# A change to a kernel

A Trainium2 kernel in raw Bass. Each change is traced through the code before it is run; then its result is given, and at the end why.

## The inputs

From the reference program:

~~~python
kernel_name = 'mk_recurrent_d2_jaxref_r8_2ba5a2'
~~~

The reference program's inputs, by name, type and shape:

~~~text
L0_attn_x: float32 [2, 1024, 128]
L0_attn_Wq: float32 [128, 128]
L0_attn_bq: float32 [128]
L0_attn_Wk: float32 [128, 128]
L0_attn_bk: float32 [128]
L0_attn_Wv: float32 [128, 128]
L0_attn_bv: float32 [128]
L0_attn_Wp: float32 [128, 128]
L0_attn_bp: float32 [128]
L0_attn_bias_table: float32 [249, 16]
L0_attn_temperature: float32 [1]
L0_ffn_router_w: float32 [8, 128]
L0_ffn_expert_bias: float32 [8]
L0_ffn_w1: float32 [8, 256, 128]
L0_ffn_w3: float32 [8, 256, 128]
L0_ffn_w2: float32 [8, 128, 256]
L0_ffn_sw1: float32 [2, 256, 128]
L0_ffn_sw3: float32 [2, 256, 128]
L0_ffn_sw2: float32 [2, 128, 256]
L1_attn_W_Q: float32 [128, 128]
L1_attn_W_K: float32 [128, 128]
L1_attn_W_V: float32 [128, 128]
L1_attn_W_O: float32 [128, 128]
L1_ffn_ln1_w: float32 [128]
L1_ffn_ln1_b: float32 [128]
L1_ffn_ln2_w: float32 [128]
L1_ffn_ln2_b: float32 [128]
L1_ffn_smha_sim: float32 [128, 8]
L1_ffn_smha_gates: float32 [8]
L1_ffn_q_proj: float32 [8, 128, 128]
L1_ffn_k_proj: float32 [8, 128, 128]
L1_ffn_v_proj: float32 [8, 128, 128]
L1_ffn_o_proj: float32 [8, 128, 128]
L1_ffn_moe_sim: float32 [128, 8]
L1_ffn_moe_gates: float32 [8]
L1_ffn_w1: float32 [8, 128, 128]
L1_ffn_w2: float32 [8, 128, 128]
~~~

## The kernel

This version passes the check below. Parts that the changes do not touch are left out, as marked.

~~~python
import math
from contextlib import ExitStack
import concourse.bass as bass
from concourse import mybir
F32 = mybir.dt.float32
BF16 = mybir.dt.bfloat16
F32R = mybir.dt.float32r
ALU = mybir.AluOpType
ACT = mybir.ActivationFunctionType
AX = mybir.AxisListType
P = 128
C = 128
BATCH, SEQ = 2, 1024
TOK = BATCH * SEQ
NT = TOK // P
NC = TOK // 512
HEADS, HD = 16, 8
HG = 4
NG = HEADS // HG
GROUPS = BATCH * NG
KT = SEQ // P
PARTS = 3
PAIRS = HG // 2
HALVES = 2 * GROUPS
ROWS = 6 * HD
TROWS = ROWS + PARTS
Q_ROWS = ((0, 0, 3), (1, 3, 2), (2, 5, 1))
K_ROWS = ((0, 3), (3, 2), (5, 1))
RING = 4
# ... lines 30 to 32 left out
DREV = 384
# ... lines 34 to 52 left out
def s_units(layer, H):
    h = H % 2
    out = []
    for q in ((2, 3, 0, 1) if h == 0 else (4, 5, 6, 7)):
        width = SEQ if layer == 0 else (q + 1) * P
        for kh in range(2):
            w = min(512, width - 512 * kh)
            if w > 0:
                out += [("S", H, 2 * pr + hh, q, kh, w) for pr in range(PAIRS) for hh in range(2)]
# ... lines 62 to 67 left out
def s_stream(layer):
    stream, late, ends = [], [], []
    for H in range(HALVES):
        for n, what in enumerate(s_units(layer, H)):
# ... lines 72 to 75 left out
        ends.append(len(stream))
        late += [("K", H, COMBINE_AFTER), ("M", H, MAX_AFTER)]
    return stream + [(name, K) for name, K, k in late], ends
# ... lines 79 to 82 left out
def s_plan(layer):
    stream, ends = s_stream(layer)
    marks = [min(ends[H] + lead(layer, H), len(stream)) if H + 1 < HALVES else len(stream) for H in range(HALVES)]
    plan = []
    for H in range(HALVES):
        part = stream[marks[H]:marks[H + 1] if H + 1 < HALVES else len(stream)]
# ... lines 89 to 94 left out
                t_done += 512 - steps[i][1]
            here[i].append(what)
            done += cost(what)
        if layer == 1 and H == HALVES - 1:
            here[5].append(("C",))
        plan.append(here)
    return stream[:marks[0]], plan
def ring_of(layer):
    first, plan = s_plan(layer)
    place, n = {}, 0
    for what in first + [w for H in plan for step in H for w in step]:
        if what[0] != "K":
            place[what] = n
            n += 1
    return place, n
def block_net(nc, a, out):
    ctx = ExitStack()
    with ctx:
        def sb(name, shape, dt=F32):
            return ctx.enter_context(nc.sbuf_tensor(name, shape, dt))
        def sem(name):
            return ctx.enter_context(nc.semaphore(name))
        def dram(name, shape, dt):
            return nc.dram_tensor(name, shape, dt).ap()
# ... lines 119 to 125 stand in the diff
            return PS[:, n * 512 + lo:n * 512 + hi]
        xT = sb("xT", [P, TOK])
        xnT = sb("xnT", [P, TOK])
        n1T = sb("n1T", [P, TOK])
        ident = sb("ident", [P, P])
# ... lines 131 to 136 stand in the diff
        mask_qk = sb("mask_qk", [P, P], BF16)
        sum_col = sb("sum_col", [P, 32])
        prefer = sb("prefer", [P, EXP])
        wq = sb("wq", [P, 2, C])
        wk = sb("wk", [P, 2, C])
        wv = sb("wv", [P, 2, C])
        wo = sb("wo", [P, 2, NG, C])
        router = sb("router", [P, 3, 32])
        simsq = sb("simsq", [P, 2, EXP])
        cols = sb("cols", [P, 10])
        bvb = sb("bvb", [P, C])
        erow = sb("erow", [P, 3, EXP])
        small = sb("small", [P, 10, NT])
        gl = sb("gl", [P, 3, 160])
        combT = sb("combT", [P, P])
        mx = sb("mx", [P, 2, 2, 2 * 2 * 4])
        mneg = sb("mneg", [P, 2, 16])
        mrest = sb("mrest", [P, 2, 16])
        mparts = sb("mparts", [P, 2, 48], BF16)
        mrow = sb("mrow", [48, 2, P], BF16)
        sums = sb("sums", [P, 2, 16])
        rsums = sb("rsums", [P, 2, 16])
        with ExitStack() as over:
            def part(name, kib, dt=F32R):
# ... lines 161 to 163 left out
            part("below_x_lo", 8, F32)
            x_lo = part("x_lo", 8)
            part("below_e", 48, F32)
            e_hi_lo = part("e_hi_lo", 16)
            m_hi = part("m_hi", 8)
            w12_hi = part("w12_hi", 8)
            part("below_g", 4, F32)
            g_hi_lo = part("g_hi_lo", 16)
            w_hi_lo = part("w_hi_lo", 12)
            fw_lo = part("fw_lo", 24)
        arena = sb("arena", [P, 144 * 256])
        fw = sb("fw", [P, 6 * 1024])
        def at(kib, size):
            return arena[:, kib * 256:(kib + size) * 256]
        def bf(kib, size):
            return at(kib, size).bitcast(BF16)
        q_at = [4 * G for G in range(GROUPS)]
        k_at = [48, 52, 56, 60, 32, 36, 40, 44]
        Qs = [bf(k, 4).rearrange("p (r t) -> p r t", r=PAIRS) for k in q_at]
        Ks = [bf(k, 4).rearrange("p (r t) -> p r t", r=PAIRS) for k in k_at]
        ones_rows = bf(62, 2)[0:32 * PARTS, :]
        V = at(64, 8).rearrange("p (g k c) -> p g k c", g=GROUPS, k=KT)
        sT1 = at(64, 8)
        Vst = at(72, 8).rearrange("p (s k j c) -> p s k j c", s=2, k=KT, j=HG)
# ... lines 188 to 194 stand in the diff
        lrow = at(140, 2)
        q32, k32 = at(80, 8), at(88, 8)
        qsp = bf(100, 12).rearrange("p (a t) -> p a t", a=PARTS)
        ksp = bf(112, 12).rearrange("p (a t) -> p a t", a=PARTS)
        gate_tmp = at(129, 3)
        gate1_tmp = at(132, 3)
        RB = [fw[:, 0:1024].rearrange("p (s q) -> p s q", s=2), at(136, 4).rearrange("p (s q) -> p s q", s=2)]
        def gate_bufs(n):
            tmp = gate1_tmp if n == 1 else gate_tmp
            return [tmp[:, k * 128:(k + 1) * 128].rearrange("p (t e) -> p t e", e=EXP) for k in range(4)] + [
                tmp[:, 512:640].rearrange("p (e t) -> p e t", e=EXP)]
        stats = gate_tmp[:, 640:736].rearrange("p (t n) -> p t n", t=NT)
        tblr = at(124, 5)[0:HEADS, 0:REL]
        dfull = at(124, 5)[0:HEADS, 256:256 + DREV]
        dpart = at(124, 5)[0:HEADS, 640:1216].bitcast(BF16).rearrange("h (a n) -> h a n", a=PARTS)
        cwb = at(100, 16).rearrange("p (s t) -> p s t", s=2)
        fw0 = fw[:, 0:1536].rearrange("p (s n) -> p s n", s=2)
        fa = fw[:, 2048:3072].rearrange("p (s n) -> p s n", s=2)
        fg = fw[:, 3072:5120].rearrange("p (s n) -> p s n", s=4)
        x_r = [x_hi, x_lo]
        g_r = [g_hi_lo[:, 2048 * h:2048 * (h + 1)].rearrange("p (s n) -> p s n", s=4) for h in range(2)]
        w_r = w_hi_lo[:, :].rearrange("p (s h n) -> p s h n", s=2, h=2)
        fwo = fw[:, 3 * 1024:4 * 1024].rearrange("p (e c) -> p e c", e=EXP)
# ... lines 218 to 250 left out
        qk_stored = [[sem(f"qk_stored{l}{b}") for b in range(BATCH)] for l in range(2)]
        drev_ready, drev_stored = sem("drev_ready"), sem("drev_stored")
# ... lines 253 to 267 left out
        h_ld = [sem(f"h_ld{s}") for s in range(2)]
# ... lines 269 to 308 left out
        def _(sp):
# ... lines 310 to 312 left out
            first = [(dst[:, 0, :], a[name]) for dst, name in ((wq, "L0_attn_Wq"), (wk, "L0_attn_Wk"), (wv, "L0_attn_Wv"))]
            first += [(cols[:, k:k + 1], a[name].rearrange("(p a) -> p a", a=1)) for k, name in enumerate(("L0_attn_bq", "L0_attn_bk"))]
            first += [(temp, a["L0_attn_temperature"].partition_broadcast(P)), (bvb[:, :], a["L0_attn_bv"].partition_broadcast(P)),
                      (erow[:, 0, :], a["L0_ffn_expert_bias"].partition_broadcast(P))]
            assert len(first) == FIRST_LOADS
            for dst, src in first:
# ... lines 319 to 326 left out
            late += [(cols[:, k:k + 1], a[name].rearrange("(p a) -> p a", a=1)) for k, name in enumerate((
                "L0_attn_bp", "L1_ffn_ln1_w", "L1_ffn_ln1_b", "L1_ffn_ln2_w", "L1_ffn_ln2_b"), 2)]
            late += [(dst[:, 1, :], a[name]) for dst, name in ((wq, "L1_WQT"), (wk, "L1_WKT"), (wv, "L1_WVT"))]
            for l, name in enumerate(("L0_attn_Wp", "L1_WOT")):
                w_v = a[name].rearrange("(g j d) c -> j d g c", g=NG, j=HG)
                late += [(wo[32 * j:32 * j + HD, l, :, :], w_v[j]) for j in range(HG)]
            assert len(late) == LATE_LOADS
            for dst, src in late:
                sp.dma_start(dst, src).then_inc(late_in, 16)
            def store_qk(l, b):
                sp.wait_ge(split_done, 4 * l + 2 * b + 1)
                for part, row, times in Q_ROWS:
                    src = qsp[:, part, b * SEQ:(b + 1) * SEQ]
                    for n in range(times):
                        dst = bass.AP(tensor=q_dram[l].tensor, offset=(b * HEADS * ROWS + (row + n) * HD) * SEQ,
                                      ap=[[ROWS * SEQ, HEADS], [SEQ, HD], [1, SEQ]])
                        sp.dma_start(dst, src).then_inc(qk_stored[l][b], 16)
                sp.wait_ge(split_done, 4 * l + 2 * b + 2)
                for row, parts in K_ROWS:
                    for n in range(parts):
                        dst = bass.AP(tensor=k_dram[l].tensor, offset=(b * HEADS * TROWS + (row + n) * HD) * SEQ,
                                      ap=[[TROWS * SEQ, HEADS], [SEQ, HD], [1, SEQ]])
                        sp.dma_start(dst, ksp[:, n, b * SEQ:(b + 1) * SEQ]).then_inc(qk_stored[l][b], 16)
            def load_stacks(l, n):
                for hh in range(2):
                    for dr, rows, at_ in ((q_dram[l], ROWS, q_at), (k_dram[l], TROWS, k_at)):
                        src = bass.AP(tensor=dr.tensor, offset=(2 * n * HG + hh) * rows * SEQ,
                                      ap=[[SEQ, rows], [2 * rows * SEQ, 2 * PAIRS], [1, SEQ]])
                        dst = bf(at_[2 * n], 8)[64 * hh:64 * hh + rows, :].rearrange("p (r t) -> p r t", r=2 * PAIRS)
                        sp.dma_start(dst, src).then_inc(att[l][f"ld{n}"], 16)
# ... lines 357 to 365 stand in the diff
                if H:
                    sp.wait_ge(A["m_ld"], 64 * H)
                for j in range(HG):
                    row, first = 64 * (j % 2) + ROWS, 12 * (PAIRS * (j % 2) + j // 2)
                    dst = Qs[G][row:row + PARTS, j // 2, 512 * h:512 * (h + 1)].rearrange("p (q t) -> p q t", t=P)
                    sp.dma_start(dst, mrow[first:first + 12, H % 2, :]).then_inc(A["m_ld"], 16)
            def sums_out(l, H):
                sp.wait_ge(att[l]["o_ev"], H + 1)
                sp.dma_start(sums[:, H % 2, :], Osb[HD:P:32, H % 2, :].rearrange("j (c e) -> j c e", e=16))\
                    .then_inc(att[l]["sum_in"], 16)
            def sums_back(l, H):
                A = att[l]
                sp.wait_ge(A["sum_inv"], H + 1)
                sp.dma_start(sum_dram[l][H].rearrange("j (c e) -> (j c) e", e=16), rsums[:, H % 2, :]).then_inc(A["sum_out"], 16)
                sp.wait_ge(A["sum_out"], 16 * (H + 1))
                if H >= 1:
                    sp.wait_ge(A["r_done"], H)
                src = bass.AP(tensor=sum_dram[l].tensor, offset=H * HG * 512, ap=[[512, HG], [0, 32], [1, 512]])
                sp.dma_start(RB[l][:, H % 2, :], src).then_inc(A["rb_in"], 16)
            def attention_feed(l, between=None):
                A = att[l]
                max_rows(l, 0)
                for H in range(HALVES):
                    if H >= 1:
                        sums_out(l, H - 1)
                    if l == 0 and H % 2 == 1 and H // 2 + 2 < GROUPS:
                        sp.wait_ge(A["st_ps"], HG * steps_before(l, H))
                        load_bias(H // 2 + 2)
                    if l == 1 and H + 1 < HALVES:
                        max_rows(l, H + 1)
                    if H >= 1:
                        sums_back(l, H - 1)
                    if l == 0 and H + 1 < HALVES:
                        max_rows(l, H + 1)
                    if between and H == HALVES - 1:
                        between()
                sums_out(l, HALVES - 1)
                sums_back(l, HALVES - 1)
            sp.wait_ge(ones_set, 1)
            for l in range(2):
                dst = bass.AP(tensor=k_dram[l].tensor, offset=ROWS * SEQ, ap=[[TROWS * SEQ, GROUPS * HG], [SEQ, PARTS], [1, SEQ]])
                sp.dma_start(dst, ones_rows).then_inc(ones_stored, 16)
            for b in range(BATCH):
                store_qk(0, b)
# ... lines 410 to 417 stand in the diff
            for b in range(BATCH):
                sp.wait_ge(qk_stored[0][b], 16 * 12)
            sp.wait_ge(ones_stored, 16 * 2)
            comb_rows = comb_dram[0].rearrange("(e t) k -> e (t k)", e=EXP)
            def load_gate(e, slot):
                sp.dma_start(cwb[:, slot, :], comb_rows[e].partition_broadcast(P)).then_inc(f_c[slot], 16)
            load_gate(0, 1)
            def next_expert(n, slot, routed, first=False):
                sp.wait_ge(wlo_made, n + 1)
                sp.dma_start(fw0[:, slot, 0:768], a["ffn_w"][n + 2]).then_inc(f_w[slot], 16)
                if routed:
                    if not first:
                        sp.wait_ge(gw_made, n * 8)
                    load_gate(n + 1, slot)
            next_expert(0, 0, True, True)
            next_expert(1, 1, True)
            with sp.Fori(0, 2) as it:
                next_expert(it * 2 + 2, 0, True)
                next_expert(it * 2 + 3, 1, True)
            next_expert(6, 0, True)
# ... lines 438 to 444 stand in the diff
            load_bias(1)
            load_stacks(0, 3)
            attention_feed(0)
            sp.wait_ge(att[0]["r_done"], HALVES)
            sp.wait_ge(y_ev, NC)
            for n_, name in enumerate(("q_proj", "k_proj", "v_proj", "o_proj", "w1", "w2")):
                sp.dma_start(fw[:, n_ * 1024:(n_ + 1) * 1024].rearrange("p (e c) -> p e c", e=EXP),
                             a["L1_ffn_" + name].rearrange("e c h -> c e h")).then_inc(fw_in, 16)
            store_qk(1, 0)
            sp.wait_ge(qk_stored[1][0], 16 * 12)
            load_stacks(1, 0)
            load_stacks(1, 1)
            store_qk(1, 1)
            sp.wait_ge(z_ready, 12)
            sp.wait_ge(qk_stored[1][1], 16 * 12)
            load_stacks(1, 2)
            load_stacks(1, 3)
            rows = [comb_dram[n].rearrange("(e t) k -> e (t k)", e=EXP) for n in (1, 2)]
            def load_rw(n, *experts):
                for e in experts:
                    sp.dma_start(rwb[e], rows[n][e].partition_broadcast(P)).then_inc(rw_in[e], 16)
            def load_first_rw():
                sp.wait_ge(att[1]["ring_free"], place[1]["C",] + 1)
                sp.dma_start(comb_dram[1], combT[:, :]).then_inc(comb_stored, 16)
                sp.wait_ge(comb_stored, 32)
                sp.wait_ge(att[1]["st_ps"], HG * steps_before(1, 12))
                load_rw(0, 0, 1, 2, 3, 4, 5)
            attention_feed(1, load_first_rw)
            sp.wait_ge(att[1]["st_ps"], HG * steps_before(1, HALVES))
            load_rw(0, 6, 7)
            sp.wait_ge(cb_ev, 2)
            sp.dma_start(comb_dram[2], combT[:, :]).then_inc(comb_stored, 16)
            sp.wait_ge(comb_stored, 48)
            load_rw(1, *range(EXP))
            o_v = out.rearrange("b (t p) c -> p (b t) c", p=P)
            for c in range(NC):
                sp.wait_ge(fin_ev, c + 1)
                sp.dma_start(o_v[:, 4 * c:4 * c + 4, :], otok[:, 4 * c:4 * c + 4, :]).then_inc(stored, 16)
            sp.wait_ge(stored, 16 * NC)
        @block.gpsimd
        def _(pool):
            own = Chain(pool, pool_own)
            g = nc.gpsimd
            g.memset(wo[:, :, :, :], 0.0).then_inc(zero_done, 1)
            g.memset(router[:, :, :], 0.0).then_inc(zero_done, 1)
            for e in range(EXP):
# ... lines 491 to 497 stand in the diff
                    (ident, [[-1, P]], 0, 1, ALU.not_equal, 1.0),
                    (identb, [[-1, P]], 0, 1, ALU.not_equal, 1.0),
                    (flip, [[1, P]], -(P - 1), 1, ALU.not_equal, 1.0),
# ... lines 501 to 512 stand in the diff
            ins.then_inc(const_done, 1)
            def attention(l):
                A = att[l]
                pool.wait_ge(v_ev, 4 * (l + 1))
                def stage(G):
                    if G >= 2:
                        pool.wait_ge(A["av_done"], steps_before(l, 2 * (G - 1)))
                    src = V[:, G, :, :].rearrange("p k (j c) -> p k j c", j=HG)
                    g.tensor_copy(Vst[:, G % 2, :, :, 0:HD], src).then_inc(A["v_staged"], 1)
                def max_parts(H):
                    par = H % 2
                    if two_halves(l, H):
                        pool.wait_ge(A["mx_ready"], two_before(l, H))
                        src = mneg[:, par, :]
                    else:
                        pool.wait_ge(A["ring_free"], last_s(l, H))
                        src = mx[:, par, 0, :]
                    part = [mparts[:, par, :].rearrange("p (h a c) -> p h a c", h=HG, a=PARTS)[:, :, a, :] for a in range(PARTS)]
                    src = src.rearrange("p (h c) -> p h c", h=HG)
                    rest = mrest[:, par, :].rearrange("p (h c) -> p h c", h=HG)
                    own.link(g.tensor_copy(part[0], src))
                    own.link(g.tensor_tensor(rest, src, part[0], ALU.subtract))
                    own.link(g.tensor_copy(part[1], rest))
                    g.tensor_tensor(part[2], rest, part[1], ALU.subtract).then_inc(A["mp_ready"], 1)
                def normalise(H):
                    G, h = H // 2, H % 2
                    pool.wait_ge(A["rb_in"], 16 * (H + 1))
                    g.tensor_tensor(OT[:, G, 512 * h:512 * (h + 1)], Osb[:, h, :], RB[l][:, h, :], ALU.mult).then_inc(A["r_done"], 1)
                stage(0)
                max_parts(0)
                for H in range(HALVES):
                    if H % 2 == 0 and H // 2 + 1 < GROUPS:
# ... lines 545 to 555 left out
            for c in range(NC):
                part = slice(512 * c, 512 * (c + 1))
# ... lines 558 to 580 left out
            for c in range(NC):
                part = slice(512 * c, 512 * (c + 1))
# ... lines 583 to 585 left out
        def _(act):
            s = nc.scalar
            def copies(first, dst, count_from):
                for c in range(NC):
                    act.wait_ge(tr_ps, count_from + c + 1)
                    s.activation(dst(c), bank(first + c), ACT.Copy).then_inc(tr_ev, 1)
            def split_hi(l, b):
                part = slice(b * SEQ, (b + 1) * SEQ)
                for n, (src, dst) in enumerate(((q32, qsp), (k32, ksp))):
                    act.wait_ge(q_ev if n == 0 else k_ev, 4 * l + 2 * b + 2)
                    s.activation(dst[:, 0, part], src[:, part], ACT.Copy).then_inc(hi_done, 1)
                for n, (src, dst) in enumerate(((q32, qsp), (k32, ksp))):
# ... lines 598 to 606 left out
            def attention(l):
# ... lines 608 to 614 left out
                for H in range(HALVES):
                    for i, (kt, off) in enumerate(t_steps(l, H)):
# ... lines 617 to 619 left out
                        for j in range(HG):
# ... lines 621 to 640 left out
            for b in range(BATCH):
# ... lines 642 to 648 left out
            for c in range(NC):
                part = slice(512 * c, 512 * (c + 1))
# ... lines 651 to 654 left out
            def g_hi(base, u, gated):
                U = base + u
                if gated:
                    act.wait_ge(gw_made, U - 7)
                else:
                    act.wait_ge(g_made, U + 1)
                if not (isinstance(U, int) and U < 4):
                    act.wait_ge(y_done, U - 3)
# ... lines 663 to 680 left out
            for b in range(BATCH):
# ... lines 682 to 692 left out
            for b in range(BATCH):
# ... lines 694 to 706 left out
            for c in range(NC):
                act.wait_ge(att[1]["pj_ps"], c + 1)
                if c == 0:
                    act.wait_ge(att[1]["v_staged"], GROUPS)
                s.activation(sT1[:, 512 * c:512 * (c + 1)], bank(c), ACT.Copy).then_inc(att[1]["pj_ev"], 1)
            with act.Fori(0, BATCH) as b:
# ... lines 713 to 722 left out
                for qt in range(KT):
# ... lines 724 to 729 left out
                    if qt in (6, 7):
                        half = qt - 6
                        act.wait_ge(o1_ps, b * 2 + half + 1)
                        s.activation(attnT[:, bass.ds(b * SEQ + 512 * half, 512)], bank(6 + half), ACT.Copy).then_inc(o1_ev, 1)
# ... lines 734 to 745 left out
            for c in range(NC):
                part = slice(512 * c, 512 * (c + 1))
# ... lines 748 to 750 left out
            with act.Fori(0, BATCH) as b:
# ... lines 752 to 769 left out
        def _(dve):
# ... lines 771 to 792 left out
            def split_rest(l, b):
                part = slice(b * SEQ, (b + 1) * SEQ)
                for n, (src, dst) in enumerate(((q32, qsp), (k32, ksp))):
                    dve.wait_ge(hi_done, 4 * l + 2 * b + n + 1)
                    v.tensor_tensor(src[:, part], src[:, part], dst[:, 0, part], ALU.subtract).then_inc(rest_done, 1)
                for n, (src, dst) in enumerate(((q32, qsp), (k32, ksp))):
# ... lines 799 to 861 left out
            def attention(l):
                A = att[l]
                def sequence(units):
                    for what in units:
# ... lines 866 to 872 left out
                        U = place[l][what]
                        dve.wait_ge(A["ring_full"], U + 1)
                        if what[0] == "S":
                            _, H, j, q, kh, w = what
                            n = 8 * (j % 2) + 4 * (j // 2) + q % 4
                            v.reduce_max(mx[:, H % 2, kh, n:n + 1], bank(U % RING, 0, w), axis=AX.X, negate=True).then_inc(A["ring_free"], 1)
                        elif what[0] == "M":
# ... lines 880 to 882 left out
                            v.tensor_copy(mrow[:, H % 2, :], bank(U % RING, 0, P)[0:48, :]).then_inc(A["ring_free"], 1)
                        else:
                            v.tensor_copy(combT[:, :], bank(U % RING, 0, P)).then_inc(A["ring_free"], 1)
# ... lines 886 to 910 left out
            def values(l, first):
                for c in range(NC):
                    dve.wait_ge(v_ps, 4 * l + c + 1)
                    b, k0 = c // 2, 4 * (c % 2)
                    dst = V[:, b * NG:(b + 1) * NG, k0:k0 + 4, :].rearrange("p g k c -> p k g c")
                    src = bank(first + c).rearrange("p (k g c) -> p k g c", k=4, g=NG)
                    if l == 0:
                        bias = bvb[:, :].rearrange("p (g c) -> p g c", g=NG).unsqueeze(1).to_broadcast([P, 4, NG, 32])
# ... lines 919 to 921 left out
            for b in range(BATCH):
# ... lines 923 to 933 left out
            own.link(v.tensor_scalar(dfull[:, DREV - 1 - REL:DREV - 1], tblr[:, :], tblr[:, 0:1], qscale[0:HEADS, :],
                                     ALU.subtract, ALU.mult))
            own.link(v.tensor_copy(dpart[:, 0, :], dfull[:, :]))
            own.link(v.tensor_tensor(dfull[:, :], dfull[:, :], dpart[:, 0, :], ALU.subtract))
            own.link(v.tensor_copy(dpart[:, 1, :], dfull[:, :]))
            v.tensor_tensor(dpart[:, 2, :], dfull[:, :], dpart[:, 1, :], ALU.subtract).then_inc(drev_ready, 1)
            dve.wait_ge(lg_ps, 1)
            dve.wait_ge(const_done, 1)
            lg = gate_bufs(0)[0]
            own.link(v.tensor_copy(by_tile(lg[:, :, :].rearrange("p t e -> p (t e)")), logits_of(2)[:, :, :, 0:EXP]))
            own.link(v.tensor_tensor(lg[:, :, :], lg[:, :, :], per_expert(erow[:, 0, :]), ALU.add))
            gate(0)
            dve.wait_ge(gate_exp, 1)
            own.link(v.tensor_scalar(gl[:, 0, 0:2 * EXP], gl[:, 0, 0:2 * EXP], 1.0, None, ALU.add))
            own.link(v.reciprocal(erow[:, 1:3, :].rearrange("p a e -> p (a e)"), gl[:, 0, 0:2 * EXP]))
            v.tensor_tensor(simsq[:, :, :], router[:, 1:3, 0:EXP], router[:, 1:3, 0:EXP], ALU.mult).then_inc(gneg, 1)
            def g_lo(base, u):
                U = base + u
                dve.wait_ge(ghi_made, U + 1)
                v.tensor_tensor(g_r[1][:, u % 4, :], fg[:, u % 4, :], g_r[0][:, u % 4, :], ALU.subtract).then_inc(glo_made, 1)
            def ffn_units(n, n_term, base, slot, kind):
                start = n_term + base
                for u in range(8):
                    if u >= 2:
                        g_lo(start, u - 2)
                    elif not (isinstance(start, int) and start == 0):
                        g_lo(start - 8, u + 6)
                    dve.wait_ge(a_made, start + u + 1)
                    if not (isinstance(start, int) and start + u < 4):
                        dve.wait_ge(glo_made, start + u - 3)
# ... lines 964 to 970 stand in the diff
            attention(0)
            for c in range(NC):
                dve.wait_ge(att[0]["pj_ps"], c + 1)
                part = slice(512 * c, 512 * (c + 1))
                dve.wait_ge(y_ev, c + 1)
                own.link(v.scalar_tensor_tensor(n1T[:, part], bank(c), bp, n1T[:, part], ALU.add, ALU.mult))
                v.tensor_tensor(xT[:, part], xT[:, part], n1T[:, part], ALU.add).then_inc(att[0]["pj_ev"], 1)
            layer_norm(2, xtok, ztok, lambda c: dve.wait_ge(tr_ev, 8 + c + 1))
            for b in range(BATCH):
                for c in (2 * b, 2 * b + 1):
                    dve.wait_ge(q_ps, 4 + c + 1)
                    v.tensor_scalar(q32[:, 512 * c:512 * (c + 1)], bank(c), 1.0 / math.sqrt(HD), None, ALU.mult).then_inc(q_ev, 1)
                split_rest(1, b)
            values(1, 0)
            dve.wait_ge(z_ready, 8)
            layer_norm(3, ztok, zz)
            gate_raw(1)
            attention(1)
            dve.wait_ge(att[1]["pj_ev"], NC)
            with dve.Fori(0, BATCH) as b:
                own.enter(b, 16)
                tok = bass.ds(b * SEQ, SEQ)
                for e in range(EXP + 1):
# ... lines 994 to 1034 left out
                for c in range(2):
                    sl = bass.ds(b * SEQ + 512 * c, 512)
# ... lines 1037 to 1042 left out
            with dve.Fori(0, BATCH) as b:
                for u in range(2 * EXP + 2):
# ... lines 1045 to 1048 left out
                    if u < 2 * EXP:
# ... lines 1050 to 1054 left out
                        v.tensor_tensor(gg[:, u % 4, :], ga[:, u % 4, :], rwb[e][:, bass.ds(b * SEQ + 512 * c, 512)], ALU.mult).then_inc(i_g, 1)
                dve.wait_ge(i_used, b * 16 + 16)
                for c in range(2):
                    sl = bass.ds(b * SEQ + 512 * c, 512)
                    v.tensor_tensor(hsT[:, sl], bank(4 + c), hsT[:, sl], ALU.add).then_inc(moe_ev, 1)
            for c in range(NC):
                part = slice(512 * c, 512 * (c + 1))
# ... lines 1062 to 1065 left out
        def _(pe):
            def mm(out_, lhsT, rhs, start=True, stop=True):
                return nc.tensor.matmul(out_, lhsT, rhs, start=start, stop=stop)
            def split_mm(out_, w, x, start=True, stop=True):
                mm(out_, w[0], x[0], start=start, stop=False)
                mm(out_, w[0], x[1], start=False, stop=False)
                return mm(out_, w[1], x[0], start=False, stop=stop)
            def transposes(src, first, ready):
                for c in range(NC):
                    ready(c)
                    for k in range(4):
                        ins = nc.tensor.transpose(bank(first + c, P * k, P * (k + 1)), src(4 * c + k), ident[:, :])
                    ins.then_inc(tr_ps, 1)
            def project_qk(l, q_first, k_first, ready):
                for b in range(BATCH):
                    for w, first, done in ((wq, q_first, q_ps), (wk, k_first, k_ps)):
                        for c in (2 * b, 2 * b + 1):
                            ready(c)
                            mm(bank(first + c), w[:, l, :], xnT[:, 512 * c:512 * (c + 1)]).then_inc(done, 1)
            def project_v(l, first, ready):
                for c in range(NC):
                    ready(c)
                    for k in range(4):
                        t = 4 * c + k
                        ins = mm(bank(first + c, P * k, P * (k + 1)), xnT[:, t * P:(t + 1) * P], wv[:, l, :])
                    ins.then_inc(v_ps, 1)
            def comb_T(n, b_):
                pe.wait_ge(comb_ready, n + 1)
                nc.tensor.transpose(bank(b_, 0, P), gate_bufs(n)[4][:, :, :].rearrange("p e t -> p (e t)"), ident[:, :]).then_inc(cb_ps, 1)
            def gate_rows(n, srcT, b_rows, b_out):
                if n:
                    pe.wait_ge(sq_ready, n)
                sq = zz.rearrange("p t c -> p (t c)")
                for c in range(NC):
                    part = slice(512 * c, 512 * (c + 1))
                    dst = PS[32 * c:32 * (c + 1), 512 * b_rows:512 * (b_rows + 1)]
                    ins = mm(dst, router[:, n, :], srcT[:, part], stop=not n)
                    if n:
                        ins = mm(dst, sum_col[:, :], sq[:, part], start=False)
                ins.then_inc(rows_ps, 1)
                if n:
                    pe.wait_ge(gneg, 1)
                    mm(bank(5, 0, EXP), ones[:, :], simsq[:, n - 1, :])
                pe.wait_ge(rows_ev, n + 1)
                for k in range(4):
                    ins = nc.tensor.transpose(bank(b_out, P * k, P * (k + 1)), lrow[:, P * k:P * (k + 1)], ident[:, :])
# ... lines 1112 to 1121 stand in the diff
                    dst = bank(U % RING, 0, w)
                    biased = l == 0 and q < 2 and kh == 1
                    masked = l == 1 and q // 4 == kh
                    ins = mm(dst, Qs[G][row:row + ROWS, pr, q * P:(q + 1) * P], Ks[G][row:row + ROWS, pr, 512 * kh:512 * kh + w],
                             stop=not (biased or masked))
# ... lines 1127 to 1137 stand in the diff
                        return
                    U = place[l][what]
                    if what[0] == "S":
                        _, H, j, q, kh, w = what
                        if what == s_units(l, H)[0] and H % 4 == 0:
                            pe.wait_ge(A[f"ld{H // 4}"], 64)
                        if l == 0 and H % 2 == 0 and q < 2:
                            pe.wait_ge(h_ld[H // 2 % 2], 64 * (H // 4 + 1))
                    elif what[0] == "M":
                        pe.wait_ge(A["mp_ready"], what[1] + 1)
                    else:
                        pe.wait_ge(comb_ready, 2)
                    if U >= RING:
                        pe.wait_ge(A["ring_free"], U - RING + 1)
                    if what[0] == "S":
                        s_unit(U, what)
                    elif what[0] == "M":
                        mm(bank(U % RING, 0, P)[0:48, :], mparts[:, what[1] % 2, :], identb[:, :]).then_inc(A["ring_full"], 1)
                    else:
                        nc.tensor.transpose(bank(U % RING, 0, P), gate_bufs(1)[4][:, :, :].rearrange("p e t -> p (e t)"),
                                            ident[:, :]).then_inc(A["ring_full"], 1)
                def st_step(H, i, j):
                    kt, off = t_steps(l, H)[i]
                    G, h, pr, row = H // 2, H % 2, j // 2, 64 * (j % 2)
                    m = HG * (steps_before(l, H) + i) + j
                    if m >= 3:
                        pe.wait_ge(A["e_done"], m - 2)
                    w = 512 - off
                    q0 = 512 * h + off
# ... lines 1167 to 1184 stand in the diff
                    kt, off = steps[i]
                    G = H // 2
                    n = steps_before(l, H) + i
                    pe.wait_ge(A["e_done"], HG * (n + 1))
                    if i == 0:
                        pe.wait_ge(A["v_staged"], G + 1)
                        if H:
                            pe.wait_ge(A["o_ev"], H)
                    for j in range(HG):
                        ins = mm(PS[32 * j:32 * (j + 1), 7 * 512 + off:8 * 512], Vst[:, G % 2, kt, j, :],
                                 Pr[:, (HG * n + j) % 8, 0:512 - off], start=i == 0, stop=i == len(steps) - 1)
                    ins.then_inc(A["av_done"], 1)
                for what in first_units[l]:
                    ring_unit(what)
                if l == 0:
                    pe.wait_ge(y_ev, NC)
                before = None
                for H in range(HALVES):
                    pe.wait_ge(A["m_ld"], 64 * (H + 1))
                    for i in range(len(t_steps(l, H))):
                        todo = unit_plan[l][H][i]
                        n = len(todo)
                        for j in range(HG):
                            st_step(H, i, j)
                            if j == 2 and before:
                                av_step(*before)
                            for what in todo[n * j // HG:n * (j + 1) // HG]:
# ... lines 1212 to 1215 left out
                for c in range(NC):
                    pe.wait_ge(A["r_done"], (8, 8, 15, 16)[c])
                    for g in range(NG):
                        ins = mm(bank(c), wo[:, l, g, :], OT[:, (c // 2) * NG + g, 512 * (c % 2):512 * (c % 2 + 1)],
                                 start=g == 0, stop=g == NG - 1)
# ... lines 1221 to 1238 left out
            def down(start, u, slot, first, last):
                pe.wait_ge(glo_made, start + u + 1)
                w0 = 512 + 128 * (u % 2)
                split_mm(bank(4 + u // 2), [w_r[:, slot, h, w0:w0 + 128] for h in range(2)],
                         [g_r[h][:, u % 4, :] for h in range(2)], start=first and u % 2 == 0,
                         stop=last and u % 2 == 1).then_inc(y_done, 1)
# ... lines 1245 to 1278 left out
            with pe.Fori(0, BATCH) as b:
# ... lines 1280 to 1287 left out
                for c in range(2):
                    for k in range(4):
                        ins = nc.tensor.transpose(bank(6 + c, P * k, P * (k + 1)), vT[:, (4 * c + k) * P:(4 * c + k + 1) * P], ident[:, :])
                    ins.then_inc(vt_ps, 1)
                pe.wait_ge(vt_ev, b * 4 + 4)
                def scores(qt):
# ... lines 1294 to 1297 left out
                    for k0 in range(0, w, 512):
                        k1 = min(w, k0 + 512)
                        ins = mm(PS[:, lo + k0:lo + k1], qT[:, qt * P:(qt + 1) * P], kT[:, k0:k1], stop=k1 != w)
                    ins = mm(PS[:, lo + w - P:lo + w], identb[:, :], mask_qk[:, :], start=False)
                    ins.then_inc(s1_ps, 1)
                def p_transposes(qt):
# ... lines 1304 to 1306 left out
                    for k in range(qt + 1):
                        ins = nc.tensor.transpose(PS[:, 2048 + k * P:2048 + (k + 1) * P], P1[qt % 2][:, k * P:(k + 1) * P], ident[:, :])
                    ins.then_inc(pt_ps, 1)
                def values(half):
                    pe.wait_ge(pt_ev, b * KT + 4 * half + 4)
                    for kt in range(4 * half + 4):
                        off = max(0, kt - 4 * half) * P
                        ins = mm(bank(6 + half, off, 512), vtok[:, kt, :], PT[:, kt, off:512], start=kt == 0, stop=kt == 4 * half + 3)
# ... lines 1315 to 1324 left out
                for e in range(EXP):
                    pe.wait_ge(ox_made, b * EXP + e + 1)
                    for c in range(2):
                        ins = mm(bank(c), fwo[:, e, :], Xe[e % 2][:, 512 * c:512 * (c + 1)], start=e == 0, stop=e == EXP - 1)
# ... lines 1329 to 1338 left out
            with pe.Fori(0, BATCH) as b:
                for u in range(2 * EXP + LAG):
                    if u < 2 * EXP:
# ... lines 1342 to 1344 left out
                        split_mm(bank(u % 4), [w_e_hi[4][:, e, :], w_e_lo[4][:, e, :]],
                                 [n2_r[h][:, bass.ds(b * SEQ + 512 * c, 512)] for h in range(2)]).then_inc(i_ps, 1)
# ... lines 1347 to 1352 left out
            for c in range(NC):
                pe.wait_ge(fin_x, c + 1)
                for k in range(4):
                    t = 4 * c + k
                    ins = nc.tensor.transpose(bank(c, P * k, P * (k + 1)), hsT[:, t * P:(t + 1) * P], ident[:, :])
# ... lines 1358 to 1362 left out
def kernel(**inputs):
# ... lines 1364 to 1384 left out
    out = nc.dram_tensor("out_x", (BATCH, SEQ, C), F32, kind="ExternalOutput").ap()
# ... lines 1386 to 1388 left out
~~~

## The check

Each version is built for the chip and then run in the instruction-level simulator with its race detector on. The run must end, and the outputs must be finite and agree with the reference within bounds. A version can fail by a data race, a semaphore race, a deadlock, NaN or inf, wrong values, a read of memory that it has not written, or a refusal by the build. The simulator fills memory that was never written with NaN and refuses most reads of bytes that still belong to an earlier tile.

## Change 1, to the kernel above

~~~diff
--- before.py
+++ after.py
@@ -119,7 +119,7 @@
         q_dram = [dram(f"q_dram{l}", (GROUPS * HG, ROWS, SEQ), BF16) for l in range(2)]
         k_dram = [dram(f"k_dram{l}", (GROUPS * HG, TROWS, SEQ), BF16) for l in range(2)]
         sum_dram = [dram(f"sum_dram{l}", (HALVES, HG, 512), F32) for l in range(2)]
-        drev_dram = dram("drev_dram", (GROUPS, HG, PARTS, DREV), BF16)
+        drev_dram = dram("drev_dram", (GROUPS, HG, 2, PARTS, DREV), BF16)
         comb_dram = [dram(f"comb_dram{n}", (P, P), F32) for n in range(3)]
         PS = ctx.enter_context(nc.psum_tensor("PS", [P, 8 * 512], F32))
         def bank(n, lo=0, hi=512):
@@ -131,6 +131,7 @@
         ones = sb("ones", [P, P])
         identb = sb("identb", [P, P], BF16)
         flip = sb("flip", [P, P], BF16)
+        flip_sw = sb("flip_sw", [P, P], BF16)
         identb_sw = sb("identb_sw", [P, P], BF16)
         mask_kq_sw = sb("mask_kq_sw", [P, P], BF16)
         mask_kq = sb("mask_kq", [P, P], BF16)
@@ -188,7 +189,7 @@
         Pr = at(80, 16).rearrange("p (s q) -> p s q", s=8)
         Osb = at(96, 4).rearrange("p (s q) -> p s q", s=2)
         OT = at(100, 32).rearrange("p (g q) -> p g q", g=GROUPS)
-        Hst = bf(132, 12).rearrange("p (s j a c) -> p s j a c", s=2, j=HG, a=PARTS)
+        Hst = bf(132, 12).rearrange("p (s r x c) -> p s r x c", s=2, r=PAIRS, x=2 * PARTS)
         xtok = at(32, 8).rearrange("p (t c) -> p t c", t=NT)
         ztok = at(40, 8).rearrange("p (t c) -> p t c", t=NT)
         zz = at(132, 8).rearrange("p (t c) -> p t c", t=NT)
@@ -357,9 +358,10 @@
             def load_bias(G):
                 parity = G % 2
                 for j in range(HG):
-                    src = bass.AP(tensor=drev_dram.tensor, offset=G * (HG * PARTS * DREV) + j * PARTS * DREV,
-                                  ap=[[1, P], [DREV, PARTS], [1, 256]])
-                    sp.dma_start(Hst[:, parity, j, :, :], src).then_inc(h_ld[parity], 16)
+                    row = 64 * (j % 2)
+                    src = bass.AP(tensor=drev_dram.tensor, offset=(G * HG + j) * 2 * PARTS * DREV,
+                                  ap=[[1, 64], [DREV, 2 * PARTS], [1, 256]])
+                    sp.dma_start(Hst[row:row + 64, parity, j // 2, :, :], src).then_inc(h_ld[parity], 16)
             def max_rows(l, H):
                 A, G, h = att[l], H // 2, H % 2
                 sp.wait_ge(A["ring_free"], place[l]["M", H] + 1)
@@ -410,8 +412,9 @@
             sp.wait_ge(drev_ready, 1)
             for part in range(PARTS):
                 for b in range(BATCH):
-                    dst = drev_dram[b * NG:(b + 1) * NG, :, part, :].rearrange("g j n -> (g j) n")
-                    sp.dma_start(dst, dpart[:, part, :]).then_inc(drev_stored, 16)
+                    for half in range(2):
+                        dst = drev_dram[b * NG:(b + 1) * NG, :, half, part, 0:DREV - 64 * half].rearrange("g j n -> (g j) n")
+                        sp.dma_start(dst, dpart[:, part, 64 * half:DREV]).then_inc(drev_stored, 16)
             sp.wait_ge(cb_ev, 1)
             sp.dma_start(comb_dram[0], combT[:, :]).then_inc(comb_stored, 16)
             sp.wait_ge(comb_stored, 16)
@@ -438,7 +441,7 @@
             next_expert(7, 1, False)
             load_stacks(0, 0)
             load_stacks(0, 2)
-            sp.wait_ge(drev_stored, 16 * PARTS * BATCH)
+            sp.wait_ge(drev_stored, 16 * PARTS * BATCH * 2)
             sp.wait_ge(y_done, 8 * FFN_SEQ)
             load_bias(0)
             load_stacks(0, 1)
@@ -491,7 +494,7 @@
                 g.memset(prefer[:, e:e + 1], float(EXP - e))
             own.link(g.memset(sum_col[:, :], 0.0))
             g.memset(sum_col[:, EXP:EXP + 1], 1.0)
-            for t_ in (ident, identb, flip, mask_kq, mask_qk, identb_sw, mask_kq_sw):
+            for t_ in (ident, identb, flip, flip_sw, mask_kq, mask_qk, identb_sw, mask_kq_sw):
                 g.memset(t_[:, :], 0.0)
             own.link(g.memset(ones[:, :], 1.0))
             for t_, pattern, base, mult, op, fill in (
@@ -501,12 +504,14 @@
                     (mask_kq, [[1, P]], 0, -1, ALU.is_ge, NEG),
                     (mask_qk, [[-1, P]], 0, 1, ALU.is_ge, NEG),
                     (identb_sw, [[-1, P]], P // 2, 1, ALU.not_equal, 1.0),
+                    (flip_sw, [[1, P]], -(P // 2 - 1), 1, ALU.not_equal, 1.0),
                     (mask_kq_sw, [[1, P]], P // 2, -1, ALU.is_ge, NEG)):
                 ins = g.affine_select(out=t_[:, :], in_=t_[:, :], compare_op=op, fill=fill, base=base,
                                       pattern=pattern, channel_multiplier=mult)
             own.link(ins)
             for t_, pattern, base, mult, op, fill in (
                     (identb_sw[:, :], [[-1, P]], -P // 2, 1, ALU.not_equal, 1.0),
+                    (flip_sw[:, :], [[1, P]], -(P + P // 2 - 1), 1, ALU.not_equal, 1.0),
                     (mask_kq_sw[0:P // 2, :], [[1, P]], -P // 2, -1, ALU.is_ge, NEG)):
                 ins = g.affine_select(out=t_, in_=t_, compare_op=op, fill=fill, base=base,
                                       pattern=pattern, channel_multiplier=mult)
@@ -964,7 +969,7 @@
                     v.tensor_tensor(fg[:, u % 4, :], bank(2 * (u % 2) + 1), fa[:, u % 2, :], ALU.mult).then_inc(g_made, 1)
                     if u == 4 and not (isinstance(n, int) and n == FFN_SEQ - 1):
                         weights_lo(n + 1, 1 - slot)
-            dve.wait_ge(drev_stored, 16 * PARTS * BATCH)
+            dve.wait_ge(drev_stored, 16 * PARTS * BATCH * 2)
             ffn_experts(dve, ffn_units)
             for u in (6, 7):
                 g_lo(72, u)
@@ -1112,10 +1117,20 @@
                 ins.then_inc(lg_ps, 1)
             def attention(l):
                 A = att[l]
-                def mask(out_, row, weights, moving):
-                    for n, (w_, m_) in enumerate(zip(weights, moving)):
-                        ins = mm(out_, w_[row:row + 64, :], m_[row:row + 64, :], start=False, stop=n == 1)
+                def half_rows(row, natural, swapped):
+                    return [(natural, swapped)[(half + row // 64) % 2][row:row + 64, :] for half in range(2)]
+                def add_rows(out_, permutation, first, moving, last):
+                    for half in range(2):
+                        ends = last and half == 1
+                        rows = slice(0, P) if ends else slice(first[half], first[half] + 64)
+                        ins = mm(out_[rows], permutation[half][:, rows], moving[half], start=False, stop=ends)
                     return ins
+                def add_columns(out_, weights, permutation, first, last):
+                    for half in range(2):
+                        c0 = first[half]
+                        ins = mm(out_[:, c0:c0 + 64], weights[half], permutation[half][:, c0:c0 + 64], start=False, stop=last and half == 1)
+                    return ins
+                FLIPPED, STRAIGHT = (64, 0), (0, 64)
                 def s_unit(U, what):
                     _, H, j, q, kh, w = what
                     G, pr, row = H // 2, j // 2, 64 * (j % 2)
@@ -1127,11 +1142,11 @@
                     if biased:
                         h0 = 256 if q == 0 else 384
                         for part in range(PARTS):
-                            ins = mm(bank(U % RING, h0, 512), flip[:, :], Hst[:, G % 2, j, part, 0:512 - h0], start=False, stop=part == PARTS - 1)
+                            rows = [Hst[row:row + 64, G % 2, pr, PARTS * half + part, 0:512 - h0] for half in range(2)]
+                            ins = add_rows(bank(U % RING, h0, 512), half_rows(row, flip, flip_sw), FLIPPED, rows, part == PARTS - 1)
                     if masked:
-                        order = (identb, identb_sw) if row == 0 else (identb_sw, identb)
-                        masks = (mask_kq, mask_kq_sw) if row == 0 else (mask_kq_sw, mask_kq)
-                        ins = mask(bank(U % RING, w - P, w), row, masks, order)
+                        ins = add_columns(bank(U % RING, w - P, w), half_rows(row, mask_kq, mask_kq_sw),
+                                          half_rows(row, identb, identb_sw), STRAIGHT, True)
                     ins.then_inc(A["ring_full"], 1)
                 def ring_unit(what):
                     if what[0] == "K":
@@ -1167,18 +1182,18 @@
                     b_ = 4 + m % 3
                     extra = []
                     if l == 0 and h == 0 and kt == KT - 2:
-                        extra = [(0, Hst[:, G % 2, j, part, 0:P]) for part in range(PARTS)]
+                        extra = [(0, part, 0) for part in range(PARTS)]
                     if l == 0 and h == 0 and kt == KT - 1:
-                        extra = [(q * P, Hst[:, G % 2, j, part, P * (1 - q):P * (2 - q)]) for q in range(2) for part in range(PARTS)]
+                        extra = [(q * P, part, P * (1 - q)) for q in range(2) for part in range(PARTS)]
                     masked = l == 1 and kt * P == q0
                     ins = mm(bank(b_, 0, w), Ks[G][row:row + TROWS, pr, kt * P:(kt + 1) * P],
                              Qs[G][row:row + TROWS, pr, q0:q0 + w], stop=not (extra or masked))
-                    for n, (c0, lhsT) in enumerate(extra):
-                        ins = mm(bank(b_, c0, c0 + P), lhsT, flip[:, :], start=False, stop=n == len(extra) - 1)
+                    for n, (c0, part, x0) in enumerate(extra):
+                        weights = [Hst[row:row + 64, G % 2, pr, PARTS * half + part, x0:x0 + P] for half in range(2)]
+                        ins = add_columns(bank(b_, c0, c0 + P), weights, half_rows(row, flip, flip_sw), FLIPPED, n == len(extra) - 1)
                     if masked:
-                        order = (identb, identb_sw) if row == 0 else (identb_sw, identb)
-                        masks = (mask_kq, mask_kq_sw) if row == 0 else (mask_kq_sw, mask_kq)
-                        ins = mask(bank(b_, 0, P), row, order, masks)
+                        ins = add_rows(bank(b_, 0, P), half_rows(row, identb, identb_sw), STRAIGHT,
+                                       half_rows(row, mask_kq, mask_kq_sw), True)
                     ins.then_inc(A["st_ps"], 1)
                 def av_step(H, i):
                     steps = t_steps(l, H)
~~~

### Trace

1. The diff, in order.
 - `drev_dram` gains a dimension of 2 before PARTS.
 - `flip_sw` is a new [P, P] bf16 SBUF tensor.
 - `Hst` becomes (s=2, r=2, x=6, c) over the same 12 KiB.
 - `load_bias` loads 64 rows per head with 6 blocks, incrementing `h_ld`.
 - The `drev_dram` store becomes two DMAs per (part, b).
 - Two waits on `drev_stored` double (sync and vector queues).
 - Pool adds one memset and two `affine_select`s for `flip_sw`.
 - On PE, `mask` gives way to `half_rows`, `add_rows` and `add_columns`, used in `s_unit` (ring banks) and `st_step` (banks 4 to 6).

2. Shapes. `bf(132, 12)` holds 6144 bf16 per partition, and 2·2·6·256 = 6144, so c=256. The old 2·4·3·256 is equal. The outer extent of `Hst` does not move.

3. Space: flip_sw adds 256 B, and the large tensors already take 8·3+144+24 = 192 KiB, so the sum is needed. The two fp32 and six bf16 [P, P] constants take 2560 B. sum_col to wo: 128+32+3072+4096 = 7328. router to combT: 384+64+40+512+96+640+1920+512 = 4168. mx to rsums: 256+128+128+192+512+128+128 = 1472. That makes 15528, and 212136 with the 196608. After the change it is 212392, below about 208 KiB (about 212,800). The overlay parts sit at offsets from the same base and total 152 KiB, under the 168 KiB of arena and fw. Lines 161 to 163 are left out, but the base of overlays and arena moves alike. It fits with about 400 B over, padding included.

4. Is every byte that `load_bias` reads from DRAM written? Half 0 stores `dpart[:, part, 0:384]` into columns 0..383. Half 1 stores `dpart[:, part, 64:384]` into columns 0..319. The load uses `[[1, 64], [DREV, 6], [1, 256]]`, so its last column is 63+255 = 318. Half 1's columns 320..383 stay unwritten but are never reached. The head stride is 2·3·384 = 2304, matching `(G * HG + j) * 2 * PARTS * DREV`. The last element, 5·384+318 = 2238, stays inside the head. The merge `g j n -> (g j) n` works, since g's stride is four of j's.

5. Counts: 3 parts · 2 batches · 2 halves = 12 DMAs, 192 increments. Both waits are 16·3·2·2 = 192, so only the full set satisfies either one. The Trainium skill on DMA engines warns that only a full count shows the data has landed, and that is what is awaited. `load_bias` still issues four DMAs, 64 per group, and PE waits `64 * (H // 4 + 1)` on `h_ld[H // 2 % 2]`: 64 for groups 0 and 1, 128 for 2 and 3. These agree.

6. Can a reload overwrite `Hst` too early? A load for G covers slot G%2: for j=0..3, rows 0 or 64 and pr 0 or 1, the whole slot. It starts after `st_ps` reaches `HG * steps_before(l, H)` at odd H. The readers remain S units of q<2 and h==0 st steps of the same group. PE issues the former before the maxima that the latter require, and matmuls complete in program order. The slot-wide footprint is unchanged, so the same wait covers it.

7. `flip_sw` contents. The first select fills where p+c = 63, giving rows 0..63 columns 63..0. The second fills where p+c = 191, giving rows 64..127 columns 127..64. Are they ordered? The memset precedes the linked memset of `ones`; the first select precedes the linked one on `mask_kq_sw`. Each Q7 core serves its own partitions, and the in-place select reads only those. The final `mask_kq_sw` select still carries `const_done`, after `flip_sw`'s last select, so the Pool completion behind `const_done` includes the new tile. The PE's own wait on the constants is in left-out lines; `flip_sw` has the same exposure there as `identb_sw`.

8. Bias in `s_unit`, j=0 (row 0). `half_rows` gives flip[0:64] then flip_sw[0:64]. Half 0 maps p to 127-p, output rows 64..127, equal to `FLIPPED[0]`. Half 1 holds drev[64+p+c], the old partition 64+p, and flip_sw maps it to 63-p, rows 0..63. For j=1 (row 64) half 0 is flip_sw[64:128], columns 191-p = 127..64, and half 1 is flip[64:128], columns 63..0. Both match the old full flip. Block index `PARTS * half + part` matches DRAM order.

9. Part 0 writes rows 64:128 then 0:64. Part 2 writes 64:128, then all 128 rows with stop. The full last write adds zeros to the upper rows, since the permutation's columns 64..127 are zero in half 1. Finite operands keep that zero. Are the written bits set? The QK matmul starts the group over 128 partitions and 512 columns, so later writes accumulate everywhere.

10. Legality: lhsT and rhs both start at row 0 or 64 with K=64; outputs start at PSUM partition 0 or 64. The Trainium skill on the PSUM buffer warns that two row tiles must not write one bank × quadrant together. Here QK (`ROWS` or `TROWS` rows from `row`) and every addition use the same 64-row half, so one bank sees one row tile until `ring_free` or `e_done` lets it be reused. The two 64-column tiles write disjoint quadrants. The full last write shares the row tile and follows in order.

11. `st_step` bias: out[m, n] = Hst[127-n, x0+m]. Half 0 writes columns 64..127, half 1 columns 0..63. For kt=7 the list has six entries, q=0 and q=1 at columns 0 and 128, x0=128 and 0, as the old slices. Stop falls on the last half of the last entry only. The stop on a column subset: previously it was 128 of 512 columns, now 64; the bits depend on start, and completion is signalled on the final matmul.

12. Masks. identb_sw rows 0..63 hold columns 64..127 and rows 64..127 hold columns 0..63. With STRAIGHT, row 0 gives identb to 0..63 and identb_sw to 64..127; row 64 gives identb_sw to 0..63 and identb to 64..127. `mask_kq_sw` pairs accordingly, so columns dropped were zeros. In `st_step`, `add_rows` with last=True writes 0:64 then all rows. The sums are identical.

13. Names: `rows` in `s_unit` is a local list and in `add_rows` a slice; there is no clash. `out_[rows]` indexes dim 0 only, as `comb_rows[e]` does elsewhere.

14. Weighing: no fault was found. The riskiest new access is the partial-partition accumulation in `add_rows`; it is closed by the full-width start of the QK matmul and by `rows = slice(0, P) if ends`. The unwritten DRAM tail is closed by 318 < 320. The forecast is a pass, with some doubt about builder rules on tiles.

Verdict before the run: it passes the check (chance of passing: 88 in 100).

### Result

The version passed the check. It also gave the right result on a Trainium2 chip.

## Why change 1 passed

A near version failed with a semaphore race:

~~~text
SemaphoreRace: DVE (I-4330) waits for semaphore $136 drev_stored >= 96, which can be met by SP (I-121) (incremented it to 16), SP (I-122) (incremented it to 32), SP (I-123) (incremented it to 48), SP (I-124) (incremented it to 64), SP (I-125) (incremented it to 80), SP (I-126) (incremented it to 96) and also by SP (I-127) (incremented it to 112), SP (I-128) (incremented it to 128), SP (I-129) (incremented it to 144), SP (I-130) (incremented it to 160), SP (I-131) (incremented it to 176), SP (I-132) (incremented it to 192): on hardware the wait may pass after either.
~~~

From that version to this one:

~~~diff
--- before.py
+++ after.py
@@ -970,5 +970,5 @@
                     if u == 4 and not (isinstance(n, int) and n == FFN_SEQ - 1):
                         weights_lo(n + 1, 1 - slot)
-            dve.wait_ge(drev_stored, 16 * PARTS * BATCH)
+            dve.wait_ge(drev_stored, 16 * PARTS * BATCH * 2)
             ffn_experts(dve, ffn_units)
             for u in (6, 7):
@@ -1122,6 +1122,7 @@
                 def add_rows(out_, permutation, first, moving, last):
                     for half in range(2):
-                        c0 = first[half]
-                        ins = mm(out_[c0:c0 + 64], permutation[half][:, c0:c0 + 64], moving[half], start=False, stop=last and half == 1)
+                        ends = last and half == 1
+                        rows = slice(0, P) if ends else slice(first[half], first[half] + 64)
+                        ins = mm(out_[rows], permutation[half][:, rows], moving[half], start=False, stop=ends)
                     return ins
                 def add_columns(out_, weights, permutation, first, last):
~~~

The change splits each `drev_dram` store in two, so the SP queue issues 3 parts · 2 batches · 2 halves = 12 DMAs. At 16 each, `drev_stored` ends at 192. The place most easily missed is the second waiter, on the vector queue, far from the stores. Here it reads `dve.wait_ge(drev_stored, 16 * PARTS * BATCH * 2)`, which is 192, so only the full set meets it.

The near version kept `16 * PARTS * BATCH`, which is 96, on that line. Its message lists I-121 to I-126 reaching 96 and I-127 to I-132 reaching 192: twelve DMAs in flight on one semaphore, and a wait at half the total that either group's increments can meet. The rule is in the message, and the Trainium skill on DMA says the same: engine completions of a later DMA can fill the count of an earlier one.

The near version also differs in `add_rows`: its last matmul wrote 64 rows with `stop`, where this version takes `slice(0, P) if ends`. The message says nothing of that line, so what the 64-row ending alone would do is not run. The full-width form adds zeros to the other 64 rows, because that permutation's remaining columns are zero.

The trace in hindsight. The forecast was right. Step 5 decided it: 12 DMAs, 192 increments, both waits at 192, the very count the near version missed on the vector queue. Steps 9 and 12 give different row orders for `add_rows` because one uses FLIPPED and the other STRAIGHT; both are right. Step 3 rested on left-out lines 161 to 163 and an assumed base, and its 152 KiB counts only the printed parts: `x_hi`, which `x_r` uses, is set up on none of the printed lines; step 7 on PE's unprinted wait for the constants. The build and run settle both for this version. Step 14's doubt about the builder's rules on 64-row tiles is settled for the form with the full-width last matmul.

To carry over. When a change splits DMAs that share one semaphore, recount the total and check every wait on that semaphore on every queue against it, including waits far from the stores.
